# A change to a kernel

A Trainium2 kernel in raw Bass for eight cores. Each change is traced through the code before it is run; then its result is given, and at the end why.

## The kernel

This version passes the check below. Parts that the changes do not touch are left out, as marked.

~~~python
import numpy as np
import ml_dtypes
import concourse.bass as bass
import concourse.mybir as mybir
from concourse.bass_utils import run_bass_kernel_spmd
F32 = mybir.dt.float32
BF16 = mybir.dt.bfloat16
I32 = mybir.dt.int32
AF = mybir.ActivationFunctionType
ALU = mybir.AluOpType
AX = mybir.AxisListType.X
ts = bass.ts
ds = bass.ds
D = 1024
T = 2048
EC = 8
TTILES = 16
HP = 8
HID = 3072
HCH = 24
INV127 = 1.0 / 127.0
EPS = 1e-5
RING = 8
# ... lines 24 to 27 left out
             20: ("bb", 0)}
# ... lines 29 to 35 stand in the diff
def places(hp):
    return FF_COUNT[hp + 1] + len(aux_of(hp))
def place(hp, j):
    aux = aux_of(hp)
    if j in aux:
        return aux[j]
    return "f", sum(FF_COUNT[:hp + 1]) + j - sum(1 for a in aux if a < j)
# ... lines 43 to 47 left out
def count_units():
    unit, load_of, free_at, loads = {}, {}, [], []
    n = 0
    for hp in range(-1, HP):
        for j in range(places(hp)):
# ... lines 53 to 78 left out
            if kind in ("q", "k"):
                if i == 0:
                    loads.append((kind, hp + 1, 0))
                    free_at.append(None)
# ... lines 83 to 88 stand in the diff
def count_tanh(unit):
    fs = [f for f in range(288) if ff(f)[1] == "gate" or ff(f)[1:5:3] == ("down", 2)]
    return {f: n for n, f in enumerate(fs)}, [unit["f", f] for f in fs]
UNIT, LOAD_OF, FREE_AT, LOADS, NUNITS = count_units()
# ... lines 93 to 100 left out
    def place(self, name, shape, dtype, off):
        nbytes = int(np.prod(shape[1:])) * mybir.dt.size(dtype)
        off = int(off)
        assert off + nbytes <= self.size, (name, off, nbytes)
        assert off % 32 == 0, (name, off)
        return self.nc.alloc_sbuf_tensor_at(name, list(shape), dtype,
                                            offset=self.base + off)
# ... lines 108 to 113 left out
    nsel = np.zeros((128, 4, 8), dtype=np.float32)
# ... lines 115 to 131 left out
def build():
    nc = bass.Bass("TRN2", target_bir_lowering=False)
    def ext(name, shape, dtype=F32):
        return nc.dram_tensor(name, shape, dtype, kind="ExternalInput").ap()
# ... lines 136 to 142 stand in the diff
    Wo0_d = ext("Wo0b", [128, EC, D])
    bL0_d = ext("bL0", [128, 4, EC])
    wg_d = ext("wgb", [HCH, 128, EC, 128], I32)
    wu_d = ext("wub", [HCH, 128, EC, 128], I32)
# ... lines 147 to 154 stand in the diff
    bsel_d = ext("bsel", [8, D])
    w8_d = ext("w8", [1, 8])
# ... lines 157 to 162 stand in the diff
    C = make_constants()
    consts_dram = {k: nc.inline_tensor(v, k + "_c").ap() for k, v in C.items()}
    ident = nc.alloc_sbuf_tensor("ident", [128, 128], BF16)
    ones = nc.alloc_sbuf_tensor("ones", [128, 128], BF16)
    tri2 = nc.alloc_sbuf_tensor("tri2", [128, 2, 128], BF16)
    nsel = nc.alloc_sbuf_tensor("nsel", [128, 4, 8], BF16)
    ident8 = nc.alloc_sbuf_tensor("ident8", [8, 8], F32)
    ones8 = nc.alloc_sbuf_tensor("ones8", [8, 128], F32)
    half2 = nc.alloc_sbuf_tensor("half2", [128, 2], F32)
    neg1col = nc.alloc_sbuf_tensor("neg1col", [128, 1], F32)
    epscol = nc.alloc_sbuf_tensor("epscol", [128, 1], F32)
    bL0 = nc.alloc_sbuf_tensor("bL0_sb", [128, 4, EC], F32)
# ... lines 175 to 181 stand in the diff
    bst = nc.alloc_sbuf_tensor("bst", [128, 2, 2, 6], F32)
    mv = nc.alloc_sbuf_tensor("mv", [128, 2, 2], F32)
    rs0 = nc.alloc_sbuf_tensor("rs0", [128, 2, 2], F32)
# ... lines 185 to 194 left out
    KB = 1024
    ar = Arena(nc, 205 * KB)
    XN = ar.place("XN", [128, EC, T], BF16, 0)
    VX = ar.place("VX", [128, HP, TTILES, 2, 66], BF16, 32 * KB)
    oH = 65 * KB
    H = ar.place("H", [128, HCH, 1024], BF16, oH)
    WV0 = ar.place("WV0", [128, EC, D], BF16, oH)
    XL = ar.place("XL", [128, 4, D], F32, oH + 16 * KB)
# ... lines 203 to 208 left out
    for hp in range(1, HP):
        Y.append(ar.place(f"Y{hp}", [128, T], BF16, 32 * KB + (hp - 1) * 4224))
    WLAND = ar.place("WLAND", [128, 4, 512], F32, 165 * KB)
    WACC = ar.place("WACC", [128, 512], F32, 173 * KB)
    WMB = ar.place("WMB", [128, 2, 512], BF16, 175 * KB)
    YS = ar.place("YS", [128, 2, 2, 512], F32, 177 * KB)
    RB = ar.place("RB", [128, 2, 512], F32, 185 * KB)
    TH = ar.place("TH", [128, 2, 512], F32, 189 * KB)
# ... lines 217 to 256 stand in the diff
        return PS[:, i * 512 + lo:i * 512 + hi]
# ... lines 258 to 266 stand in the diff
    d_gsp = [sem(f"d_gsp{i}") for i in range(4)]
# ... lines 268 to 280 stand in the diff
    sqn, dgd, bpr, bsq, nb = sem("sqn"), sem("dgd"), sem("bpr"), sem("bsq"), sem("nb")
    s_mm, expd, msk, pv_mm, ys, rcp, y_n = (sem("s_mm"), sem("expd"), sem("msk"),
                                            sem("pv_mm"), sem("ys"), sem("rcp"),
                                            sem("y_n"))
    wmx = sem("wmx")
    l_sp, l_xp = sem("l_sp"), sem("l_xp")
    d_mm, d_ev, x1d, x1sq, st_mm = (sem("d_mm"), sem("d_ev"), sem("x1d"), sem("x1sq"),
                                    sem("st_mm"))
# ... lines 289 to 299 stand in the diff
    s1_mm, dist, e1, e2 = sem("s1_mm"), sem("dist"), sem("e1"), sem("e2")
    sum1_mm, rec1, pv1_mm, f_nrm, f_gate, x2d = (
        sem("sum1_mm"), sem("rec1"), sem("pv1_mm"), sem("f_nrm"), sem("f_gate"),
        sem("x2d"))
    fm = lambda ap: ap.rearrange("(c p) t -> p c t", p=128)
    POOL_OC = (3, 7)
    DVE_OC = (0, 1, 2, 4, 5, 6)
    w1 = lambda ap: ap.rearrange("(c p) f -> p c f", p=128)
    WSTEPS = [(c, half, k) for c in range(EC) for half in range(2) for k in range(8)]
    NG = HP * 20
    LAST_XN = max(UNIT["f", 144 + 95], UNIT["k", HP - 1, 3])
    def places_of(hp, i):
        n = places(hp)
# ... lines 313 to 318 stand in the diff
        for k in range(g % 20 + 1):
            n += GROUPS[k][1] >= 2 * GROUPS[k][0]
        return g // 20 * 8 + n
    def down_no(f):
# ... lines 323 to 345 stand in the diff
            if w >= 4:
# ... lines 347 to 370 left out
        def recips_in(yq):
# ... lines 372 to 376 left out
            if yq:
                e.wait_ge(y_n, yq)
            for a in range(2):
                e.dma_start(out=RB[0:64, a, :],
# ... lines 381 to 393 stand in the diff
                mix_land(s + 3)
# ... lines 395 to 400 left out
            if s < NG:
                for j in places_of(hp, i):
                    kind, f = place(hp, j)
                    if kind == "f" and ff(f)[1:5:3] == ("down", 2):
# ... lines 405 to 443 stand in the diff
                        ).then_inc(d_x2[oc], 16)
# ... lines 445 to 458 left out
    def run_gpsimd(e):
# ... lines 460 to 466 stand in the diff
            e.tensor_tensor(mxs[:, :], mxp[:, :], half2[:, :], ALU.pow).then_inc(bsq, 1)
# ... lines 468 to 501 stand in the diff
                    p = 2 * n + POOL_OC.index(oc)
                    if p:
                        e.wait_ge(l_xp, p)
                    e.tensor_tensor(TDP[:, :], X1[n % 2][:, oc, :], MB[:, :], ALU.subtract
                                    ).then_inc(l_sp, 1)
                    e.wait_ge(l_sp, p + 1)
                    e.wait_ge(l_rs, n + 1)
                    e.tensor_tensor(XN1[:, oc, ts(n, 512)], TDP[:, :], RSTD[:, :], ALU.mult
                                    ).then_inc(l_xp, 1)
                    continue
                d = 6 * n + DVE_OC.index(oc)
                if d >= 2:
# ... lines 514 to 520 stand in the diff
            t.wait_ge(nrm0, n + 1)
            if n >= 2:
                t.wait_ge(tr_cp, 2 * (n - 1))
            for c in range(EC):
# ... lines 525 to 543 stand in the diff
            else:
                t.wait_ge(f_ev, n - 1)
        def weights(hp, j):
            l = LOAD_OF[hp, j]
            t.wait_ge(d_ring[l % RING], 16 * (l // RING + 1))
            return WR[:, l % RING, :, :]
# ... lines 550 to 564 left out
        def spread(hp):
            n = UNIT["bb", hp, 0]
            t.wait_ge(dgd, 2 * (hp + 1))
            bank_for(n)
            t.matmul(BK(6 + n % 2, 0, 16), ones8[:, :], dg[:, :, :], start=True, stop=True
# ... lines 570 to 576 stand in the diff
                for c in range(EC):
# ... lines 578 to 583 stand in the diff
            W = weights(hp, j)
            n = UNIT["f", f if what != "down" else f - part + 2]
# ... lines 586 to 602 left out
        def side_work(hp, j):
# ... lines 604 to 608 left out
            elif kind == "bb":
# ... lines 610 to 615 stand in the diff
            hp, (qb, pr) = g // 20, GROUPS[g % 20]
# ... lines 617 to 628 left out
        def weighted(g):
# ... lines 630 to 635 left out
            for a in range(2):
                for rr in range(2):
                    kt = 2 * pr + rr
                    c = max(kt - 4 * qb, 0) * 128
                    mm = t.matmul(BK(4 + a, c, 512)[0:65, :], VX[:, hp, kt, a, 0:65],
# ... lines 641 to 656 stand in the diff
            hp, i = g // 20, g % 20
# ... lines 658 to 665 left out
        def norm_sums(r):
            n, oc = r // EC, r % EC
            t.wait_ge(x1sq, r + 1)
            if oc == 0:
                if n == 0:
                    t.wait_ge(ys, 8 * HP)
                elif n == 1:
                    t.wait_ge(f_ev, NUNITS)
                else:
                    t.wait_ge(l_var, n - 1)
            t.matmul(BK(4 + 2 * (n % 2)), ones[:, :], X1BF[:, r % 4, :],
                     start=(oc == 0), stop=(oc == EC - 1))
            t.matmul(BK(5 + 2 * (n % 2)), ones[:, :], X1SQ[:, r % 4, :],
                     start=(oc == 0), stop=(oc == EC - 1)).then_inc(st_mm, 1)
        for r in range(32):
            n, oc = r // EC, r % EC
            if oc == 0:
                t.wait_ge(y_n, 4 * (HP - 1) + n + 1)
            t.wait_ge(*((expd, 2 * NG) if r < 4 else (d_ev, r - 3)))
            for c in range(EC):
                mm = t.matmul(BK(r % 4), WO0[:, c, ts(oc, 128)], Y[c][:, ts(n, 512)],
                              start=(c == 0), stop=(c == EC - 1))
# ... lines 688 to 725 stand in the diff
            for tl in range(4):
                for j in range(EC):
                    mm = t.matmul(BK(6, n * 4 + tl, n * 4 + tl + 1),
                                  SQ1[:, j, ts(tl, 128)], ones[:, 0:1],
# ... lines 730 to 745 stand in the diff
            for j in range(EC):
                mm = t.matmul(BK(u % 4), XN1[:, j, ts(tt, 128)], WVO[:, j, ts(half, 512)],
# ... lines 748 to 752 left out
        for u in range(32):
            n, oc = u // EC, u % EC
            t.wait_ge(*((vo_ev, 29 + u) if u < 4 else (g1_ev, u - 3)))
            for j in range(EC):
                mm = t.matmul(BK(u % 4), WMX[:, j, ts(oc, 128)], XN1[:, j, ts(n, 512)],
                              start=(j == 0), stop=(j == EC - 1))
# ... lines 759 to 765 stand in the diff
# ... lines 766 to 789 left out
        for n in range(4):
            for oc in range(EC):
                if n < 3:
                    s_unit((n + 1) * TTILES + 2 * oc)
# ... lines 794 to 801 stand in the diff
                    mm.then_inc(sum1_mm, 1)
                p = n * EC + oc
                t.wait_ge(*((qsq_ev, 4) if p < 2 else (f_nrm, p - 1)))
                for kt in range(TTILES):
                    mm = t.matmul(BK(4 + p % 2), VO[:, kt, ts(oc, 128)], ET1[:, n % 2, kt, :],
# ... lines 807 to 815 stand in the diff
                v.wait_ge(rc0, n - 1)
            for h in range(2):
                op = v.bn_stats(bst[:, n % 2, h, :], XL[:, n % 4, ts(h, 512)])
            op.then_inc(st0, 1)
            v.wait_ge(st0, n + 1)
            v.bn_aggr(mv[:, n % 2, :], bst[:, n % 2, :, :]).then_inc(ag0, 1)
        def normalise(n):
# ... lines 823 to 827 left out
            v.tensor_scalar(XTOK[:, n % 2, :], XL[:, n % 4, :], mv[:, n % 2, 0:1],
                            rs0[:, n % 2, 1:2], ALU.subtract, ALU.mult).then_inc(nrm0, 1)
        moments(0)
        for n in range(TTILES):
# ... lines 832 to 838 stand in the diff
            v.wait_ge(f_mm, n + 1)
            if n == 0:
                v.wait_ge(d_m, 16)
# ... lines 842 to 887 left out
        def side_work(hp, j):
# ... lines 889 to 895 left out
            elif kind == "bo":
# ... lines 897 to 902 stand in the diff
            qb, pr = GROUPS[g % 20]
            v.wait_ge(expd, 2 * g + 2)
            for rr in range(2):
                r = 2 * pr + rr - 4 * qb
                blk = ET[:, g % 2, :, rr, ts(r, 128)]
# ... lines 908 to 915 stand in the diff
            if k == 7 and w >= 16:
                v.wait_ge(d_wpark, 16 * (w // 8 - 1))
            if k == 0:
                v.tensor_scalar(WACC[:, :], WLAND[:, w % 4, :], w8col[:, 0:1], None,
                                ALU.mult).then_inc(wmx, 1)
# ... lines 921 to 948 left out
        def gated(r):
# ... lines 950 to 952 left out
            if r == 0:
                v.wait_ge(f_ev, NUNITS)
            if r >= 2:
                v.wait_ge(x1d, r - 1)
            v.scalar_tensor_tensor(TS[:, r % 2, :], BK(r % 4), bop[:, oc:oc + 1],
                                   GB[n % 2][:, oc, :], ALU.add, ALU.mult).then_inc(d_ev, 1)
# ... lines 959 to 965 stand in the diff
            v.wait_ge(l_sq, n + 1)
            v.scalar_tensor_tensor(VAR[:, :], BK(5 + 2 * (n % 2)), 1.0 / D, VAR[:, :],
                                   ALU.mult, ALU.subtract).then_inc(l_var, 1)
# ... lines 969 to 992 left out
# ... lines 993 to 1003 stand in the diff
            n, oc = u // EC, u % EC
            v.wait_ge(k1_ev, u + 1)
            if n and oc == 0:
# ... lines 1007 to 1015 stand in the diff
            v.tensor_add(VO[:, tt, ts(half, 512)], BVOB[:, ts(half, 512)], BK(u % 4)
                         ).then_inc(vo_ev, 1)
        v.wait_ge(ksq_mm, 4)
        v.tensor_scalar_mul(nksq[:, :], BK(6, 0, TTILES), -1.0).then_inc(nksq_ev, 1)
# ... lines 1020 to 1051 left out
        for n in range(4):
            for oc in range(EC):
# ... lines 1054 to 1056 left out
                if oc == 0:
                    v.wait_ge(sum1_mm, n + 1)
# ... lines 1059 to 1065 stand in the diff
                         ).then_inc(sd0, 1)
        def turned(n):
            s.wait_ge(tr_mm, n + 1)
            for h in range(2):
# ... lines 1070 to 1090 stand in the diff
            n, tn = UNIT["f", f], TANH_NO[f]
            s.wait_ge(f_mm, n + 1)
            if tn >= 2:
                s.wait_ge(f_ev, TANH_UNIT[tn - 2] + 1)
            s.activation(TH[:, tn % 2, :], FB(n), AF.Tanh, scale=0.5 * INV127).then_inc(th, 1)
# ... lines 1096 to 1127 left out
        def moments(n):
            s.wait_ge(st_mm, EC * (n + 1))
            if n:
                s.wait_ge(l_sub, 6 * n)
                s.wait_ge(l_sp, 2 * n)
            s.activation(MB[:, :], BK(4 + 2 * (n % 2)), AF.Copy, scale=1.0 / D
                         ).then_inc(l_mb, 1)
            if n:
                s.wait_ge(l_ln, n)
                s.wait_ge(l_rs, n)
            s.activation(VAR[:, :], BK(4 + 2 * (n % 2)), AF.Square, scale=1.0 / D
                         ).then_inc(l_sq, 1)
        def roots(n):
            s.wait_ge(l_var, n + 1)
            s.activation(VAR[:, :], VAR[:, :], AF.Ln, bias=EPS).then_inc(l_ln, 1)
            s.wait_ge(l_ln, n + 1)
            if n:
                s.wait_ge(l_xn, 6 * n)
                s.wait_ge(l_xp, 2 * n)
            s.activation(RSTD[:, :], VAR[:, :], AF.Exp, scale=-0.5).then_inc(l_rs, 1)
        for i4 in range(4):
            s.wait_ge(d_gsp[i4], 16 * 8)
        for r in range(32):
            n, oc = r // EC, r % EC
            s.wait_ge(x1d, r + 1)
            if r >= 4:
                s.wait_ge(st_mm, r - 3)
            s.copy(X1BF[:, r % 4, :], X1[n % 2][:, oc, :])
            s.activation(X1SQ[:, r % 4, :], X1[n % 2][:, oc, :], AF.Square).then_inc(x1sq, 1)
            if n and oc == 2:
# ... lines 1158 to 1181 stand in the diff
            s.activation(G1[:, oc, ts(n, 512)], BK(u % 4), AF.Silu,
                         bias=bmixcol[:, oc:oc + 1]).then_inc(g1_ev, 1)
# ... lines 1184 to 1206 left out
def stage_inputs(inputs):
    def f32(name):
        return np.asarray(inputs[name], dtype=np.float32)
    def i32(name):
        return np.asarray(inputs[name], dtype=np.int32)
# ... lines 1212 to 1221 left out
    def blocks(w, nblk):
        return np.ascontiguousarray(
            w.reshape(nblk, 128, -1, 128).transpose(0, 3, 2, 1))
    def turned(w):
        return np.ascontiguousarray(w.reshape(D, EC, 128).transpose(2, 1, 0))
    shared = {
# ... lines 1228 to 1233 left out
        "wub": blocks(i32("L0_ffn_w_up"), HCH),
        "wdb": np.ascontiguousarray(
# ... lines 1236 to 1243 stand in the diff
        "bsel": bsel,
        "w8": w8,
    }
    in_maps = []
# ... lines 1248 to 1254 stand in the diff
def kernel(**inputs):
# ... lines 1256 to 1262 left out
~~~

## The check

Each version is built for the chip and then run in the instruction-level simulator with its race detector on. The run must end, and the outputs must be finite and agree with the reference within bounds. A version can fail by a data race, a semaphore race, a deadlock, NaN or inf, wrong values, a read of memory that it has not written, or a refusal by the build. The simulator fills memory that was never written with NaN and refuses most reads of bytes that still belong to an earlier tile. The race detector takes semaphore waits and drains, with what follows from them, as order. Queue order serves between TensorE's matmuls and transposes, except in the row-tile case below; on another engine it does not order a compute instruction's write after an earlier compute instruction's read, whatever the distance. It also counts as data races, when nothing orders them, two engines on one PSUM bank and 32-partition quadrant, reads included; two matmuls from different row tiles of one tiling mode into one bank and quadrant; and two Pool instructions in which different Q7 cores both read or both write the same 16 partitions, the cores being counted from each operand's start partition. A wait on an engine's compute instruction covers its earlier compute instructions. Most reads of SBUF or PSUM bytes last written under another tensor's name are refused, padding included.

## Change 1, to the kernel above

~~~diff
--- before.py
+++ after.py
@@ -29,7 +29,10 @@
 AUX_NEXT = {6: ("q", 0), 7: ("q", 1), 8: ("q", 2), 9: ("q", 3), 16: ("nq", 0),
             17: ("k", 0), 18: ("k", 1), 19: ("k", 2), 20: ("k", 3), 27: ("nk", 0),
             34: ("bb", 0)}
-AUX_LAST = {18: ("bo", 0)}
+AUX_LAST = {0: ("bm", 0), 7: ("bo", 0)}
+for _n, _j in enumerate((14, 15, 16, 17, 24, 25, 26, 27, 34, 35, 36, 37, 44, 45, 46, 47)):
+    AUX_LAST[_j] = ("wv", _n)
+AUX_LAST.update({48: ("vb", 0), 49: ("vb", 1)})
 FF_COUNT = (12, 36, 36, 36, 36, 36, 36, 30, 30)
 def aux_of(hp):
     return AUX_FIRST if hp < 0 else (AUX_NEXT if hp < HP - 1 else AUX_LAST)
@@ -83,6 +86,11 @@
                 load_of[hp, j] = len(loads) - 1
                 if i == 3:
                     free_at[-1] = n
+            if kind == "wv":
+                if i % 2 == 0:
+                    loads.append((kind, i // 2, 0))
+                    free_at.append(n + 1)
+                load_of[hp, j] = len(loads) - 1
             unit[kind, hp + 1, i] = n
             n += 1
     return unit, load_of, free_at, loads, n
@@ -136,7 +144,7 @@
     def internal(name, shape, dtype=F32):
         return nc.dram_tensor(name, shape, dtype, kind="Internal").ap()
     x_d = ext("x", [T, D])
-    xT_d = ext("xT", [D, T])
+    xT_d = ext("xTb", [4, 128, EC, 512])
     Wq0_d = ext("Wq0b", [HP, 128, EC, 128])
     Wk0_d = ext("Wk0b", [HP, 128, EC, 128])
     Wv0_d = ext("Wv0b", [128, EC, D])
@@ -147,8 +155,8 @@
     wd_d = ext("wdb", [EC, 3, 128, EC, 128], I32)
     Wq1_d = ext("Wq1", [D, D])
     Wk1_d = ext("Wk1", [D, D])
-    Wv1T_d = ext("Wv1T", [D, D])
-    Wo1_d = ext("Wo1", [D, D])
+    Wv1_d = ext("Wv1b", [EC, 128, EC, 128])
+    Wo1_d = ext("Wo1b", [2, 128, EC, 512])
     bL1_d = ext("bL1", [128, 4, EC])
     bo1_d = ext("bo1", [1, D])
     Wsel_d = ext("WselT", [EC, 128, 8, D])
@@ -157,6 +165,7 @@
     out_d = nc.dram_tensor("outT", [D, T], F32, kind="ExternalOutput").ap()
     x1park_d = internal("x1park", [4, 128, EC, 512])
     g_d = internal("gpark", [4, 128, EC, 512], BF16)
+    wvo_d = internal("wvo", [128, EC, D], BF16)
     wmix_d = internal("wmix", [128, EC, D], BF16)
     sum_d = internal("sums", [4 * HP, 1024])
     rec_d = internal("recs", [4 * HP, 1024])
@@ -175,7 +184,6 @@
     bL1 = nc.alloc_sbuf_tensor("bL1_sb", [128, 4, EC], F32)
     bvb = nc.alloc_sbuf_tensor("bvb", [128, EC], BF16)
     bop = nc.alloc_sbuf_tensor("bop", [128, EC], F32)
-    w8sb = nc.alloc_sbuf_tensor("w8sb", [1, 8], F32)
     w8col8 = nc.alloc_sbuf_tensor("w8col8", [8, 1], F32)
     w8col = nc.alloc_sbuf_tensor("w8col", [128, 8], F32)
     bmixcol = nc.alloc_sbuf_tensor("bmixcol", [128, EC], F32)
@@ -217,40 +225,41 @@
     PB = ar.place("PB", [128, 2, 512], BF16, 193 * KB)
     GT = ar.place("GT", [128, 4, 512], BF16, 195 * KB)
     SQN = ar.place("SQN", [128, 4, 512], BF16, 199 * KB)
+    BS8 = ar.place("BS8", [8, D], F32, 165 * KB)
+    BVOB = ar.place("BVOB", [128, D], F32, 173 * KB)
+    WOH = [ar.place("WOHa", [128, EC, 512], BF16, 129 * KB),
+           ar.place("WOHb", [128, EC, 512], BF16, 113 * KB)]
+    WVS = ar.place("WVS", [128, 4, 512], BF16, 199 * KB)
+    BVR = ar.place("BVR", [128, EC, 128], BF16, 203 * KB)
     WO0 = ar.place("WO0", [128, EC, D], BF16, 0)
     X1 = [ar.place("X1a", [128, EC, 512], F32, 16 * KB),
-          ar.place("X1b", [128, EC, 512], F32, 65 * KB)]
+          ar.place("X1b", [128, EC, 512], F32, 97 * KB)]
+    XN1 = ar.place("XN1", [128, EC, T], BF16, 65 * KB)
+    WK1 = [ar.place("WK1a", [128, 4, D], BF16, 113 * KB),
+           ar.place("WK1b", [128, 4, D], BF16, 129 * KB)]
     GB = [ar.place("GBa", [128, EC, 512], BF16, 165 * KB),
-          ar.place("GBb", [128, EC, 512], BF16, 145 * KB)]
+          ar.place("GBb", [128, EC, 512], BF16, 121 * KB)]
+    TD = ar.place("TD", [128, 2, 512], F32, 137 * KB)
+    TDP = ar.place("TDP", [128, 512], F32, 141 * KB)
+    RSTD = ar.place("RSTD", [128, 512], F32, 143 * KB)
     TS = ar.place("TS", [128, 2, 512], F32, 189 * KB)
     X1BF = ar.place("X1BF", [128, 4, 512], BF16, 193 * KB)
     X1SQ = ar.place("X1SQ", [128, 4, 512], BF16, 197 * KB)
+    VAR = ar.place("VAR", [128, 512], F32, 201 * KB)
     MB = ar.place("MB", [128, 512], F32, 203 * KB)
-    VAR = ar.place("VAR", [128, 512], F32, 201 * KB)
-    RSTD = ar.place("RSTD", [128, 512], F32, 159 * KB)
-    TD = ar.place("TD", [128, 2, 512], F32, 153 * KB)
-    TDP = ar.place("TDP", [128, 512], F32, 157 * KB)
     K1 = ar.place("K1", [128, EC, T], BF16, 0)
     VO = ar.place("VO", [128, TTILES, D], BF16, 32 * KB)
-    BO1 = ar.place("BO1", [1, D], F32, 61 * KB)
-    G1 = ar.place("G1", [128, EC, T], BF16, 65 * KB)
-    BS8 = ar.place("BS8", [8, D], F32, 65 * KB)
-    WV1T = ar.place("WV1T", [128, EC, D], BF16, 81 * KB)
-    WO1 = ar.place("WO1", [128, EC, D], BF16, 97 * KB)
+    ET1 = ar.place("ET1", [128, 2, TTILES, 512], BF16, 65 * KB)
     WQ1 = ar.place("WQ1", [128, EC, D], BF16, 97 * KB)
     X2 = ar.place("X2", [128, EC, 512], F32, 97 * KB)
-    XN1 = ar.place("XN1", [128, EC, T], BF16, 113 * KB)
-    ET1 = ar.place("ET1", [128, 2, TTILES, 512], BF16, 113 * KB)
+    G1 = ar.place("G1", [128, EC, T], BF16, 113 * KB)
     WVO = ar.place("WVO", [128, EC, D], BF16, 145 * KB)
     Q1 = ar.place("Q1", [128, EC, T], BF16, 145 * KB)
-    BVOB = ar.place("BVOB", [128, D], F32, 161 * KB)
-    WK1 = ar.place("WK1", [128, EC, D], BF16, 165 * KB)
-    WMX = ar.place("WMX", [128, EC, D], BF16, 181 * KB)
-    QSQB = ar.place("QSQB", [128, 4, 512], F32, 181 * KB)
-    FT = ar.place("FT", [128, 2, 512], F32, 189 * KB)
-    REC = ar.place("REC", [128, 2, 512], F32, 193 * KB)
+    WMX = ar.place("WMX", [128, EC, D], BF16, 177 * KB)
+    QSQB = ar.place("QSQB", [128, 4, 512], F32, 177 * KB)
+    FT = ar.place("FT", [128, 2, 512], F32, 185 * KB)
+    REC = ar.place("REC", [128, 2, 512], F32, 189 * KB)
     SQ1 = ar.place("SQ1", [128, EC, 512], BF16, 197 * KB)
-    BVR = ar.place("BVR", [128, EC, 128], BF16, 203 * KB)
     PS = nc.alloc_psum_tensor("PS", [128, 4096], F32)
     PS3 = PS[:, :].rearrange("p (b c) -> p b c", b=8)
     def BK(i, lo=0, hi=512):
@@ -258,9 +267,10 @@
     def FB(n):
         return BK(6 + n % 2)
     sem = nc.alloc_semaphore
-    d_const, d_m = sem("d_const"), sem("d_m")
+    d_const, d_m, d_first = sem("d_const"), sem("d_m"), sem("d_first")
     d_xl = [sem(f"d_xl{i}") for i in range(4)]
-    d_wv0, d_wo0 = sem("d_wv0"), sem("d_wo0")
+    d_wv0 = [sem("d_wv0a"), sem("d_wv0b")]
+    d_wo0 = sem("d_wo0")
     d_ring = [sem(f"d_ring{i}") for i in range(RING)]
     d_wland = [sem(f"d_wland{i}") for i in range(4)]
     d_wpark = sem("d_wpark")
@@ -268,13 +278,13 @@
     d_sum, d_sc, d_rc, d_rb = sem("d_sum"), sem("d_sc"), sem("d_rc"), sem("d_rb")
     d_x1 = [sem("d_x1a"), sem("d_x1b")]
     d_g = [sem("d_ga"), sem("d_gb")]
-    d_park = sem("d_park")
-    d_bs, d_bo1 = sem("d_bs"), sem("d_bo1")
-    d_w1k, d_w1v, d_w1o, d_w1q, d_wmx = (sem("d_w1k"), sem("d_w1v"), sem("d_w1o"),
-                                         sem("d_w1q"), sem("d_wmx"))
+    d_park = [sem("d_parka"), sem("d_parkb")]
+    d_bs, d_bvb, d_woh = sem("d_bs"), sem("d_bvb"), [sem("d_woha"), sem("d_wohb")]
+    d_wvs, d_wvo = [sem(f"d_wvs{i}") for i in range(4)], sem("d_wvo")
+    d_w1k, d_w1q, d_wmx = sem("d_w1k"), sem("d_w1q"), sem("d_wmx")
     d_x2 = [sem(f"d_x2_{i}") for i in range(EC)]
     d_out = [sem("d_out0"), sem("d_out1")]
-    vones, w8_mm, w8_cp, bvb_cp = sem("vones"), sem("w8_mm"), sem("w8_cp"), sem("bvb_cp")
+    vones, bvb_cp = sem("vones"), sem("bvb_cp")
     st0, ag0, sd0, rc0, nrm0 = sem("st0"), sem("ag0"), sem("sd0"), sem("rc0"), sem("nrm0")
     tr_mm, tr_cp, v_mm, v_cp = sem("tr_mm"), sem("tr_cp"), sem("v_mm"), sem("v_cp")
     f_mm, f_ev, th = sem("f_mm"), sem("f_ev"), sem("th")
@@ -289,11 +299,9 @@
     l_mb, l_sq, l_var, l_ln, l_rs, l_sub, l_xn = (sem("l_mb"), sem("l_sq"), sem("l_var"),
                                                   sem("l_ln"), sem("l_rs"), sem("l_sub"),
                                                   sem("l_xn"))
-    bmix_mm, bmix_cp, bvr = sem("bmix_mm"), sem("bmix_cp"), sem("bvr")
+    bvr = sem("bvr")
     k1_mm, k1_ev, k1_sq, ksq_mm, nksq_ev = (sem("k1_mm"), sem("k1_ev"), sem("k1_sq"),
                                             sem("ksq_mm"), sem("nksq_ev"))
-    wvo_mm, wvo_ev, bvo_mm, bvo_ev = (sem("wvo_mm"), sem("wvo_ev"), sem("bvo_mm"),
-                                      sem("bvo_ev"))
     vo_mm, vo_ev, g1_mm, g1_ev = sem("vo_mm"), sem("vo_ev"), sem("g1_mm"), sem("g1_ev")
     q1_mm, q1_ev, q1_sq, qsq_mm, qsq_ev = (sem("q1_mm"), sem("q1_ev"), sem("q1_sq"),
                                            sem("qsq_mm"), sem("qsq_ev"))
@@ -313,6 +321,11 @@
         return range(i * n // 20, (i + 1) * n // 20)
     def block_end(yq):
         return yq // 4 * 20 + LAST_OF_QB[yq % 4]
+    V_ORDER = ([(n, h) for h in range(2) for n in range(4)]
+               + [(n, h) for n in range(4, TTILES) for h in range(2)])
+    TURN_AT = {0: 1, 1: 2, 2: 3, 7: 4}
+    for n in range(4, TTILES - 1):
+        TURN_AT[2 * n] = n + 1
     BLOCK_AT = {block_end(yq): yq for yq in range(4 * HP)}
     def diagonal(g):
         n = 0
@@ -323,23 +336,22 @@
         hf, _, oc, b, _ = ff(f)
         return hf * 16 + oc * 2 + b
     def run_sync(e):
-        for t in range(3):
+        for t in range(4):
             e.dma_start(out=XL[:, t, :], in_=x_d[ts(t, 128), :]).then_inc(d_xl[t], 16)
-        for dst, key in ((ident, "ident_bf"), (ones, "ones_bf"),
-                         (tri2, "tri2_bf"), (nsel, "nsel_bf"),
+        for t in range(4, TTILES):
+            e.wait_ge(nrm0, t - 3)
+            e.dma_start(out=XL[:, t % 4, :], in_=x_d[ts(t, 128), :]
+                        ).then_inc(d_xl[t % 4], 16)
+        for dst, key in ((ones, "ones_bf"), (tri2, "tri2_bf"), (nsel, "nsel_bf"),
                          (ident8, "ident8_f32"), (ones8, "ones8_f32"), (half2, "half2"),
-                         (neg1col, "neg1col"), (epscol, "epscol")):
+                         (neg1col, "neg1col")):
             e.dma_start(out=dst[:], in_=consts_dram[key]).then_inc(d_const, 16)
         e.dma_start(out=bL0[:], in_=bL0_d).then_inc(d_const, 16)
         e.dma_start(out=bL1[:], in_=bL1_d).then_inc(d_const, 16)
-        e.dma_start(out=w8sb[:], in_=w8_d).then_inc(d_const, 16)
+        e.dma_start(out=w8col[:], in_=w8_d[0, :].partition_broadcast(128)
+                    ).then_inc(d_const, 16)
         e.dma_start(out=w8col8[:], in_=w8_d.rearrange("o k -> k o"),
                     allow_slow_non_contiguous=True).then_inc(d_const, 16)
-        for t in range(3, TTILES):
-            if t >= 4:
-                e.wait_ge(nrm0, t - 3)
-            e.dma_start(out=XL[:, t % 4, :], in_=x_d[ts(t, 128), :]
-                        ).then_inc(d_xl[t % 4], 16)
         e.dma_start(out=M[:, :], in_=consts_dram["M"]).then_inc(d_m, 16)
         def mix_land(w):
             c, half, k = WSTEPS[w]
@@ -381,13 +393,19 @@
                             in_=rec_d[yq, ts(a, 512)].partition_broadcast(64)
                             ).then_inc(d_rb, 16)
         def load_x1(n):
-            e.dma_start(out=X1[n % 2][:], in_=fm(xT_d)[:, :, ts(n, 512)]
-                        ).then_inc(d_x1[n % 2], 16)
+            for q in range(4):
+                e.dma_start(out=X1[n % 2][:, 2 * q:2 * q + 2, :],
+                            in_=xT_d[n, :, 2 * q:2 * q + 2, :]).then_inc(d_x1[n % 2], 16)
+        def merged_spill(n):
+            half, dc = n % 2, n // 2
+            e.wait_ge(f_ev, UNIT["wv", HP, n] + 1)
+            e.dma_start(out=wvo_d[:, dc, ts(half, 512)], in_=WVS[:, n % 4, :]
+                        ).then_inc(d_wvs[n % 4], 16)
         def load_g(n):
             e.dma_start(out=GB[n % 2][:], in_=g_d[n]).then_inc(d_g[n % 2], 16)
         for w in range(3):
             mix_land(w)
-        pending = None
+        pending, merged = None, []
         for s in range(NG + 6):
             hp, i = s // 20, s % 20
             if s + 3 < 128:
@@ -405,39 +423,50 @@
                         if pending is not None:
                             gate_spill(pending)
                         pending = f
+                    if kind == "wv":
+                        merged.append(f)
+                while len(merged) > 1:
+                    merged_spill(merged.pop(0))
+            if s == 130:
+                e.wait_ge(d_wpark, 16 * 16)
+                e.dma_start(out=BS8[:], in_=bsel_d).then_inc(d_bs, 16)
+                e.dma_start(out=BVOB[:], in_=bo1_d[0, :].partition_broadcast(128)
+                            ).then_inc(d_bvb, 16)
             if s == 141:
                 e.wait_ge(f_mm, LAST_XN + 1)
                 load_x1(0)
-                e.wait_ge(d_wpark, 16 * 16)
+            if s == 146:
+                e.wait_ge(f_ev, UNIT["bm", HP, 0] + 1)
                 for i4 in range(4):
                     e.wait_ge(d_gsp[i4], 16 * 4)
                 load_g(0)
-            if s == NG - 1:
+            if s == NG:
                 gate_spill(pending)
+                merged_spill(merged.pop(0))
                 e.wait_ge(f_mm, NUNITS)
                 load_x1(1)
-                load_g(1)
-                e.wait_ge(pv_mm, NG)
-                e.dma_start(out=BO1[:], in_=bo1_d).then_inc(d_bo1, 16)
                 for i4 in range(4):
                     e.wait_ge(d_gsp[i4], 16 * 8)
+                load_g(1)
         for n in range(4):
             e.wait_ge(x1d, EC * (n + 1))
-            e.dma_start(out=x1park_d[n], in_=X1[n % 2][:]).then_inc(d_park, 16)
+            e.dma_start(out=x1park_d[n], in_=X1[n % 2][:]).then_inc(d_park[n % 2], 16)
             if n < 2:
                 e.wait_ge(d_ev, EC * (n + 1))
                 load_g(n + 2)
                 e.wait_ge(x1sq, EC * (n + 1))
                 e.wait_ge(l_sub, 6 * (n + 1))
                 e.wait_ge(l_sp, 2 * (n + 1))
-                e.wait_ge(d_park, 16 * (n + 1))
+                e.wait_ge(d_park[n], 16)
                 load_x1(n + 2)
-        e.wait_ge(l_xn, 24)
-        e.wait_ge(l_xp, 8)
+            if n == 2:
+                for i in range(4):
+                    e.wait_ge(d_wvs[i], 16 * 4)
+                e.dma_start(out=WVO[:], in_=wvo_d).then_inc(d_wvo, 16)
+        e.wait_ge(y_n, 4 * HP)
+        e.wait_ge(x1sq, 32)
+        e.wait_ge(st_mm, 32)
         e.dma_start(out=WMX[:], in_=wmix_d).then_inc(d_wmx, 16)
-        e.wait_ge(x1sq, 32)
-        e.wait_ge(d_park, 64)
-        e.dma_start(out=BS8[:], in_=bsel_d).then_inc(d_bs, 16)
         e.wait_ge(q1_mm, 32)
         for oc in range(EC):
             e.dma_start(out=X2[:, oc, :], in_=x1park_d[0, :, oc, :]
@@ -460,7 +489,7 @@
         def ring_load(l):
             what, c, part = LOADS[l]
             src = {"q": lambda: Wq0_d[c], "k": lambda: Wk0_d[c], "gate": lambda: wg_d[c],
-                   "up": lambda: wu_d[c], "down": lambda: wd_d[c, part]}[what]()
+                   "up": lambda: wu_d[c], "wv": lambda: Wv1_d[c], "down": lambda: wd_d[c, part]}[what]()
             e.dma_start(out=WR[:, l % RING, :, :], in_=src).then_inc(d_ring[l % RING], 16)
         def guard(hp):
             e.wait_ge(bpr, hp + 1)
@@ -468,34 +497,49 @@
             e.wait_ge(bsq, hp + 1)
             e.tensor_scalar(negB[:, 2 * hp:2 * hp + 2], mxs[:, :], -0.125, None, ALU.mult
                             ).then_inc(nb, 1)
-        for c in range(EC):
-            e.dma_start(out=WV0[:, c, :], in_=Wv0_d[:, c, :]).then_inc(d_wv0, 16)
-        for l in range(RING):
-            ring_load(l)
+        for half in range(2):
+            e.dma_start(out=WV0[:, :, ts(half, 512)], in_=Wv0_d[:, :, ts(half, 512)]
+                        ).then_inc(d_wv0[half], 16)
         for hp in range(HP):
             op = e.memset(VX[:, hp, :, :, 64:66], 1.0)
         op.then_inc(vones, 1)
-        e.wait_ge(d_const, 16 * 13)
-        hp, wo0 = 0, False
+        e.wait_ge(v_mm, 16)
+        for l in range(RING):
+            ring_load(l)
+        e.wait_ge(d_const, 16 * 11)
+        def merge_load(i):
+            if i < 4:
+                e.wait_ge(f_mm, LAST_XN + 1)
+                e.dma_start(out=WO0[:, 2 * i:2 * i + 2, :], in_=Wo0_d[:, 2 * i:2 * i + 2, :]
+                            ).then_inc(d_wo0, 16)
+            elif i < 6:
+                e.wait_ge(f_ev, UNIT["k", HP - 1, 3] + 1)
+                c = 4 * (i - 4)
+                e.dma_start(out=WOH[0][:, c:c + 4, :], in_=Wo1_d[0, :, c:c + 4, :]
+                            ).then_inc(d_woh[0], 16)
+            else:
+                e.wait_ge(s_mm, 20 * (HP - 1))
+                c = 4 * (i - 6)
+                e.dma_start(out=WOH[1][:, c:c + 4, :], in_=Wo1_d[1, :, c:c + 4, :]
+                            ).then_inc(d_woh[1], 16)
+        hp, extra = 0, 0
         for l in range(RING, len(LOADS)):
             free = FREE_AT[l - RING]
             if hp < HP and free > UNIT["bb", hp, 0]:
                 guard(hp)
                 hp += 1
-            if free > LAST_XN and not wo0:
-                e.wait_ge(f_mm, LAST_XN + 1)
-                e.dma_start(out=WO0[:], in_=Wo0_d).then_inc(d_wo0, 16)
-                wo0 = True
+            if extra < 8 and free > (LAST_XN if extra < 6 else UNIT["bm", HP, 0]):
+                merge_load(extra)
+                extra += 1
             e.wait_ge(f_mm, free + 1)
             ring_load(l)
+        assert extra == 8 and hp == HP
         e.wait_ge(f_mm, NUNITS)
-        e.dma_start(out=WV1T[:], in_=w1(Wv1T_d)).then_inc(d_w1v, 16)
-        e.dma_start(out=WO1[:], in_=w1(Wo1_d)).then_inc(d_w1o, 16)
+        e.wait_ge(x1d, 8)
+        for h in range(2):
+            e.dma_start(out=WK1[h][:], in_=w1(Wk1_d)[:, 4 * h:4 * h + 4, :]
+                        ).then_inc(d_w1k, 16)
         for n in range(4):
-            if n == 3:
-                e.wait_ge(y_n, 4 * HP)
-                e.wait_ge(d_ev, 24)
-                e.dma_start(out=WK1[:], in_=w1(Wk1_d)).then_inc(d_w1k, 16)
             e.wait_ge(l_mb, n + 1)
             for oc in range(EC):
                 if oc in POOL_OC:
@@ -514,7 +558,9 @@
                     e.wait_ge(l_xn, d - 1)
                 e.tensor_tensor(TD[:, d % 2, :], X1[n % 2][:, oc, :], MB[:, :], ALU.subtract
                                 ).then_inc(l_sub, 1)
-        e.wait_ge(bvo_mm, 2)
+        e.wait_ge(d_park[1], 32)
+        e.wait_ge(x1sq, 32)
+        e.wait_ge(l_sub, 24)
         e.dma_start(out=WQ1[:], in_=w1(Wq1_d)).then_inc(d_w1q, 16)
     def run_tensor(t):
         def turn(n):
@@ -525,19 +571,16 @@
                 mm = t.matmul(BK(2 * (n % 2) + c // 4, c % 4 * 128, c % 4 * 128 + 128),
                               XTOK[:, n % 2, ts(c, 128)], ident[:, :], start=True, stop=True)
             mm.then_inc(tr_mm, 1)
-        def values(n):
+        def values(u):
+            n, half = V_ORDER[u]
             t.wait_ge(tr_cp, 2 * (n + 1))
-            for half in range(2):
-                u = 2 * n + half
-                if u >= 4:
-                    t.wait_ge(v_cp, u - 3)
-                if u == 3:
-                    t.wait_ge(w8_cp, 1)
-                for c in range(EC):
-                    mm = t.matmul(BK(4 + u % 4), XN[:, c, ts(n, 128)],
-                                  WV0[:, c, ts(half, 512)], start=(c == 0),
-                                  stop=(c == EC - 1))
-                mm.then_inc(v_mm, 1)
+            if u >= 4:
+                t.wait_ge(v_cp, u - 3)
+            for c in range(EC):
+                mm = t.matmul(BK(4 + u % 4), XN[:, c, ts(n, 128)],
+                              WV0[:, c, ts(half, 512)], start=(c == 0),
+                              stop=(c == EC - 1))
+            mm.then_inc(v_mm, 1)
         def bank_for(n):
             if n < 2:
                 t.wait_ge(v_cp, 32)
@@ -570,7 +613,7 @@
                      ).then_inc(f_mm, 1)
         def output_bias():
             n = UNIT["bo", HP, 0]
-            t.wait_ge(d_wo0, 16)
+            t.wait_ge(d_wo0, 64)
             t.wait_ge(bvb_cp, 1)
             bank_for(n)
             for oc in range(EC):
@@ -578,6 +621,31 @@
                     mm = t.matmul(BK(6 + n % 2, oc, oc + 1), WO0[:, c, ts(oc, 128)],
                                   bvb[:, c:c + 1], start=(c == 0), stop=(c == EC - 1),
                                   skip_group_check=True)
+            mm.then_inc(f_mm, 1)
+        def mixed_bias():
+            n = UNIT["bm", HP, 0]
+            t.wait_ge(d_bs, 16)
+            bank_for(n)
+            for oc in range(EC):
+                mm = t.matmul(BK(6 + n % 2, oc, oc + 1), BS8[0:8, ts(oc, 128)],
+                              w8col8[0:8, 0:1], start=True, stop=True, skip_group_check=True)
+            mm.then_inc(f_mm, 1)
+        def merged(hp, j, i):
+            n = UNIT["wv", HP, i]
+            W = weights(hp, j)
+            t.wait_ge(d_woh[i % 2], 32)
+            bank_for(n)
+            for c in range(EC):
+                mm = t.matmul(FB(n), W[:, c, :], WOH[i % 2][:, c, :], start=(c == 0),
+                              stop=(c == EC - 1))
+            mm.then_inc(f_mm, 1)
+        def merged_bias(half):
+            n = UNIT["vb", HP, half]
+            t.wait_ge(bvr, 1)
+            bank_for(n)
+            for c in range(EC):
+                mm = t.matmul(FB(n), BVR[:, c, :], WOH[half][:, c, :], start=(c == 0),
+                              stop=(c == EC - 1))
             mm.then_inc(f_mm, 1)
         def feed_forward(hp, j, f):
             hf, what, c, b, part = ff(f)
@@ -610,6 +678,12 @@
                 spread(hp + 1)
             elif kind == "bo":
                 output_bias()
+            elif kind == "bm":
+                mixed_bias()
+            elif kind == "wv":
+                merged(hp, j, i)
+            elif kind == "vb":
+                merged_bias(i)
             else:
                 norms(UNIT[kind, hp + 1, 0], 8 * (hp + 1) + (4 if kind == "nq" else 8))
         def scores(g):
@@ -641,16 +715,16 @@
                                   ET[:, g % 2, a, rr, c:512], start=(kt == 0),
                                   stop=(kt == 4 * qb + 3), skip_group_check=True)
             mm.then_inc(pv_mm, 1)
-        t.wait_ge(d_const, 16 * 13)
-        t.matmul(BK(7, 0, 8), ones8[0:1, :], w8sb[0:1, :], start=True, stop=True
-                 ).then_inc(w8_mm, 1)
+        t.wait_ge(d_first, 32)
         turn(0)
-        t.wait_ge(d_wv0, 16 * EC)
+        for u in range(32):
+            if u in TURN_AT:
+                turn(TURN_AT[u])
+            if u == 0 or u == 4:
+                t.wait_ge(d_wv0[u // 4], 16)
+            values(u)
         t.wait_ge(vones, 1)
-        for n in range(TTILES):
-            if n + 1 < TTILES:
-                turn(n + 1)
-            values(n)
+        t.wait_ge(d_const, 16 * 11)
         for j in range(places(-1)):
             side_work(-1, j)
         for g in range(NG):
@@ -688,38 +762,18 @@
             mm.then_inc(d_mm, 1)
             if r >= 3:
                 norm_sums(r - 3)
-        def wvo_unit(w):
-            dc, half = w // 2, w % 2
-            t.wait_ge(*((d_ev, 29 + w) if w < 4 else (wvo_ev, w - 3)))
-            for j in range(EC):
-                mm = t.matmul(BK(w % 4), WV1T[:, j, ts(dc, 128)], WO1[:, j, ts(half, 512)],
-                              start=(j == 0), stop=(j == EC - 1))
-            mm.then_inc(wvo_mm, 1)
-        t.wait_ge(d_w1v, 16)
-        t.wait_ge(d_w1o, 16)
-        for w in range(16):
-            wvo_unit(w)
-            if w < 3:
-                norm_sums(29 + w)
-        t.wait_ge(bvr, 1)
-        t.wait_ge(d_bo1, 16)
-        t.wait_ge(l_var, 3)
-        for b in range(2):
-            for j in range(EC):
-                t.matmul(BK(4 + b), BVR[:, j, :], WO1[:, j, ts(b, 512)],
-                         start=(j == 0), stop=False)
-            t.matmul(BK(4 + b), ones8[0:1, :], BO1[0:1, ts(b, 512)],
-                     start=False, stop=True).then_inc(bvo_mm, 1)
         def k1_block(n):
             t.wait_ge(l_xn, 6 * (n + 1))
             t.wait_ge(l_xp, 2 * (n + 1))
             for oc in range(EC):
                 u = n * EC + oc
-                t.wait_ge(*((wvo_ev, 13 + u) if u < 4 else (k1_ev, u - 3)))
+                t.wait_ge(*((d_ev, 29 + u) if u < 4 else (k1_ev, u - 3)))
                 for j in range(EC):
-                    mm = t.matmul(BK(u % 4), WK1[:, j, ts(oc, 128)], XN1[:, j, ts(n, 512)],
+                    mm = t.matmul(BK(u % 4), WK1[j // 4][:, j % 4, ts(oc, 128)], XN1[:, j, ts(n, 512)],
                                   start=(j == 0), stop=(j == EC - 1))
                 mm.then_inc(k1_mm, 1)
+                if u < 3:
+                    norm_sums(29 + u)
         def k_squares(n):
             t.wait_ge(k1_sq, EC * (n + 1))
             t.wait_ge(l_var, 4)
@@ -730,16 +784,12 @@
                                   start=(j == 0), stop=(j == EC - 1),
                                   skip_group_check=True)
             mm.then_inc(ksq_mm, 1)
-        t.wait_ge(d_w1k, 16)
+        t.wait_ge(d_w1k, 32)
         for n in range(4):
             k1_block(n)
             if n:
                 k_squares(n - 1)
-        t.wait_ge(d_bs, 16)
-        for oc in range(EC):
-            mm = t.matmul(BK(7, oc, oc + 1), BS8[0:8, ts(oc, 128)], w8col8[0:8, 0:1],
-                          start=True, stop=True, skip_group_check=True)
-        mm.then_inc(bmix_mm, 1)
+        t.wait_ge(d_wvo, 16)
         for u in range(32):
             tt, half = u // 2, u % 2
             t.wait_ge(*((k1_ev, 29 + u) if u < 4 else (vo_ev, u - 3)))
@@ -759,7 +809,8 @@
             mm.then_inc(g1_mm, 1)
         def q_squares(n):
             t.wait_ge(q1_sq, EC * (n + 1))
-            t.wait_ge(*((bvo_ev, 2) if n < 2 else (qsq_ev, n - 1)))
+            if n >= 2:
+                t.wait_ge(qsq_ev, n - 1)
             for j in range(EC):
                 mm = t.matmul(BK(4 + n % 2), ones[:, :], SQ1[:, j, :],
                               start=(j == 0), stop=(j == EC - 1))
@@ -794,8 +845,8 @@
                     s_unit((n + 1) * TTILES + 2 * oc + 1)
                 if oc == 0:
                     t.wait_ge(e2, TTILES * (n + 1))
-                    t.wait_ge(*((rec1, n - 1) if n >= 2 else (nksq_ev, 1) if n == 0
-                                else (bmix_cp, 1)))
+                    if n != 1:
+                        t.wait_ge(*((rec1, n - 1) if n else (nksq_ev, 1)))
                     for kt in range(TTILES):
                         mm = t.matmul(BK(6 + n % 2), ones[:, :], ET1[:, n % 2, kt, :],
                                       start=(kt == 0), stop=(kt == TTILES - 1))
@@ -807,9 +858,6 @@
                                   start=(kt == 0), stop=(kt == TTILES - 1))
                 mm.then_inc(pv1_mm, 1)
     def run_vector(v):
-        v.wait_ge(d_const, 16 * 13)
-        v.wait_ge(w8_mm, 1)
-        v.tensor_copy(w8col[:], BK(7, 0, 8)).then_inc(w8_cp, 1)
         def moments(n):
             v.wait_ge(d_xl[n % 4], 16 * (n // 4 + 1))
             if n >= 2:
@@ -832,7 +880,11 @@
             if n + 1 < TTILES:
                 moments(n + 1)
             normalise(n)
+        v.wait_ge(d_const, 16 * 11)
         v.tensor_copy(bvb[:, :], bL0[:, 2, :]).then_inc(bvb_cp, 1)
+        for j in range(EC):
+            op = v.tensor_scalar(BVR[:, j, :], ones[:, :], bL1[:, 2, j:j + 1], None, ALU.mult)
+        op.then_inc(bvr, 1)
         def project(hp, kind, b):
             n = UNIT[kind, hp, b]
             i = 0 if kind == "q" else 1
@@ -897,6 +949,21 @@
                 n = UNIT["bo", HP, 0]
                 v.wait_ge(f_mm, n + 1)
                 v.tensor_add(bop[:, :], bL0[:, 3, :], BK(6 + n % 2, 0, EC)).then_inc(f_ev, 1)
+            elif kind == "bm":
+                n = UNIT["bm", HP, 0]
+                v.wait_ge(f_mm, n + 1)
+                v.tensor_copy(bmixcol[:, :], BK(6 + n % 2, 0, EC)).then_inc(f_ev, 1)
+            elif kind == "wv":
+                n = UNIT["wv", HP, i]
+                v.wait_ge(f_mm, n + 1)
+                if i >= 4:
+                    v.wait_ge(d_wvs[i % 4], 16 * (i // 4))
+                v.tensor_copy(WVS[:, i % 4, :], FB(n)).then_inc(f_ev, 1)
+            elif kind == "vb":
+                n = UNIT["vb", HP, i]
+                v.wait_ge(f_mm, n + 1)
+                v.wait_ge(d_bvb, 16)
+                v.tensor_add(BVOB[:, ts(i, 512)], BVOB[:, ts(i, 512)], FB(n)).then_inc(f_ev, 1)
             else:
                 norms(hp + 1, kind)
         def mask(g):
@@ -908,8 +975,6 @@
                 v.tensor_mul(blk, blk, tri2[:, :, :]).then_inc(msk, 1)
         def mix_step(w):
             c, half, k = WSTEPS[w]
-            if w == 0:
-                v.wait_ge(w8_cp, 1)
             v.wait_ge(d_wland[w % 4], 16 * (w // 4 + 1))
             if w:
                 v.wait_ge(wmx, w)
@@ -959,7 +1024,7 @@
         def residual(r):
             n, oc = r // EC, r % EC
             v.wait_ge(d_ev, r + 1)
-            v.wait_ge(d_x1[n % 2], 16 * (n // 2 + 1))
+            v.wait_ge(d_x1[n % 2], 64 * (n // 2 + 1))
             v.scalar_tensor_tensor(X1[n % 2][:, oc, :], TS[:, r % 2, :], 0.5 * INV127,
                                    X1[n % 2][:, oc, :], ALU.mult, ALU.add).then_inc(x1d, 1)
         def variance(n):
@@ -993,11 +1058,6 @@
         variance(3)
         for i in range(6):
             scale(3, i)
-        v.wait_ge(l_sp, 8)
-        v.wait_ge(l_sub, 24)
-        for j in range(EC):
-            op = v.tensor_scalar(BVR[:, j, :], ones[:, :], bL1[:, 2, j:j + 1], None, ALU.mult)
-        op.then_inc(bvr, 1)
         v.wait_ge(l_xn, 24)
         v.wait_ge(l_xp, 8)
         for u in range(32):
@@ -1007,9 +1067,7 @@
                 v.wait_ge(ksq_mm, n)
             v.tensor_mul(SQ1[:, oc, :], K1[:, oc, ts(n, 512)], K1[:, oc, ts(n, 512)]
                          ).then_inc(k1_sq, 1)
-        v.wait_ge(bmix_mm, 1)
-        v.tensor_copy(bmixcol[:, :], BK(7, 0, EC)).then_inc(bmix_cp, 1)
-        v.wait_ge(bvo_ev, 2)
+        v.wait_ge(f_ev, NUNITS)
         for u in range(32):
             tt, half = u // 2, u % 2
             v.wait_ge(vo_mm, u + 1)
@@ -1059,7 +1117,9 @@
                     v.reciprocal(REC[:, n % 2, :], BK(6 + n % 2)).then_inc(rec1, 1)
                 final(n, oc)
     def run_scalar(s):
-        s.wait_ge(d_const, 16 * 13)
+        s.dma_start(out=epscol[:], in_=consts_dram["epscol"]).then_inc(d_first, 16)
+        s.dma_start(out=ident[:], in_=consts_dram["ident_bf"]).then_inc(d_first, 16)
+        s.wait_ge(d_first, 32)
         def deviation(n):
             s.wait_ge(ag0, n + 1)
             s.activation(rs0[:, n % 2, 0:1], mv[:, n % 2, 1:2], AF.Sqrt, bias=EPS
@@ -1070,21 +1130,24 @@
                 s.copy(XN[:, 4 * h:4 * h + 4, ts(n, 128)],
                        BK(2 * (n % 2) + h).rearrange("p (c k) -> p c k", c=4)
                        ).then_inc(tr_cp, 1)
-        def values(n):
-            for half in range(2):
-                u = 2 * n + half
-                s.wait_ge(v_mm, u + 1)
-                s.copy(VX[:, 4 * half:4 * half + 4, n, :, 0:64],
-                       BK(4 + u % 4).rearrange("p (h a k) -> p h a k", h=4, a=2)
-                       ).then_inc(v_cp, 1)
+        def values(u):
+            n, half = V_ORDER[u]
+            s.wait_ge(v_mm, u + 1)
+            s.copy(VX[:, 4 * half:4 * half + 4, n, :, 0:64],
+                   BK(4 + u % 4).rearrange("p (h a k) -> p h a k", h=4, a=2)
+                   ).then_inc(v_cp, 1)
         deviation(0)
-        for n in range(TTILES):
-            if n + 1 < TTILES:
-                deviation(n + 1)
-            turned(n)
-            if n:
-                values(n - 1)
-        values(TTILES - 1)
+        deviation(1)
+        turned(0)
+        for u in range(32):
+            if u in TURN_AT:
+                if TURN_AT[u] + 1 < TTILES:
+                    deviation(TURN_AT[u] + 1)
+                turned(TURN_AT[u])
+            if u:
+                values(u - 1)
+        values(31)
+        s.wait_ge(d_const, 16 * 11)
         def feed_forward(f):
             if f not in TANH_NO:
                 return
@@ -1158,24 +1221,17 @@
                 moments(n - 1)
             if n and oc == 3:
                 roots(n - 1)
-        moments(3)
-        roots(3)
-        for w in range(16):
-            s.wait_ge(wvo_mm, w + 1)
-            if w == 8:
-                s.wait_ge(l_xn, 24)
-                s.wait_ge(l_xp, 8)
-            s.copy(WVO[:, w // 2, ts(w % 2, 512)], BK(w % 4)).then_inc(wvo_ev, 1)
-        for b in range(2):
-            s.wait_ge(bvo_mm, b + 1)
-            s.copy(BVOB[:, ts(b, 512)], BK(4 + b)).then_inc(bvo_ev, 1)
-        s.wait_ge(d_park, 64)
+        s.wait_ge(d_park[0], 32)
         for u in range(32):
             n, oc = u // EC, u % EC
             s.wait_ge(k1_mm, u + 1)
             s.activation(K1[:, oc, ts(n, 512)], BK(u % 4), AF.Identity,
                          bias=bL1[:, 1, oc:oc + 1]).then_inc(k1_ev, 1)
-        s.wait_ge(bmix_cp, 1)
+            if u == 4:
+                moments(3)
+            if u == 5:
+                roots(3)
+        s.wait_ge(f_ev, NUNITS)
         for u in range(32):
             n, oc = u // EC, u % EC
             s.wait_ge(g1_mm, u + 1)
@@ -1236,8 +1292,9 @@
             i32("L0_ffn_w_down").reshape(EC, 128, 3, EC, 128).transpose(0, 2, 4, 3, 1)),
         "Wq1": np.ascontiguousarray(f32("L1_attn_Wq")),
         "Wk1": np.ascontiguousarray(f32("L1_attn_Wk")),
-        "Wv1T": np.ascontiguousarray(f32("L1_attn_Wv").T),
-        "Wo1": np.ascontiguousarray(f32("L1_attn_Wo")),
+        "Wv1b": blocks(f32("L1_attn_Wv"), EC),
+        "Wo1b": np.ascontiguousarray(
+            f32("L1_attn_Wo").reshape(EC, 128, 2, 512).transpose(2, 1, 0, 3)),
         "bL1": bias_pack("L1_attn_bq", "L1_attn_bk", "L1_attn_bv", "L1_attn_bo"),
         "bo1": np.ascontiguousarray(f32("L1_attn_bo")).reshape(1, D),
         "WselT": np.ascontiguousarray(Wsel.transpose(2, 0, 1)).reshape(EC, 128, 8, D),
@@ -1248,7 +1305,8 @@
     for c in range(8):
         m = dict(shared)
         m["x"] = np.ascontiguousarray(np.asarray(x[c], dtype=np.float32))
-        m["xT"] = np.ascontiguousarray(np.asarray(x[c], dtype=np.float32).T)
+        m["xTb"] = np.ascontiguousarray(
+            np.asarray(x[c], dtype=np.float32).reshape(4, 512, EC, 128).transpose(0, 3, 2, 1))
         in_maps.append(m)
     return in_maps
 _NC_CACHE = {}
~~~

### Trace

1. Hunks in order.
- AUX_LAST: adds "bm", sixteen "wv" and two "vb" units to head pair 7. `count_units` gives one ring load per pair of "wv".
- DRAM: `xTb`, `Wv1b`, `Wo1b` reblocked; `wvo_d` added; `w8sb` dropped.
- Arena: BS8 165K, BVOB 173K, WOH 129K/113K, WVS 199K, BVR 203K. X1b, XN1, WK1, GBb, TD, TDP, RSTD, ET1, G1, WMX and others move.
- Semaphores: d_first, split d_wv0 and d_park, d_bvb, d_woh, d_wvs, d_wvo; the wvo/bvo/bmix ones go.
- Sync: XL loads first, four-part `load_x1`, `merged_spill`, BS8/BVOB loads at s=130, WVO reload.
- Pool: WV0 by halves, `merge_load`, WK1 and WQ1 loads.
- TensorE: reordered values, new side units, K1 straight after the residual loop.
- Vector and Scalar: BVR early, "bm"/"wv"/"vb" evictions, values order, `moments(3)`/`roots(3)` inside the K1 loop.
- Host: matching reblocked inputs.

2. Does d_const still count right? Seven constants (ones, tri2, nsel, ident8, ones8, half2, neg1col), bL0, bL1, w8col, w8col8 make 11; the waits are `16 * 11`. ident and epscol arrive on d_first, 32. Both close.

3. Does the values order deadlock? `TURN_AT` is {0:1, 1:2, 2:3, 7:4, 8:5, 10:6, ..., 28:15}; V_ORDER reaches n=4 at u=8. TensorE: turn(0); u=0 turn(1); u=2 turn(3) with tr_cp 4; u=7 turn(4) with tr_cp 6. Scalar: deviations 0, 1, turned(0), then at u=2 deviation(4), turned(3), values(1). deviation(4) needs ag0 5, which comes from moments(4) before normalise(3) on Vector; deviation(3) was issued at u=1, so nothing circles. At u=7 TensorE wants v_cp 4, and Scalar has issued values 0 to 5 before its u=7. The last trips are u=28, turn 15, then values(31). Closed.

4. Does head pair 7 add up? Places: 30 f, 1 bm, 1 bo, 16 wv, 2 vb = 50, so j=48, 49 are the vb units. Between aux runs lie six f (j 1-6, 8-13, 18-23, 28-33, 38-43), one oc of two b and three parts; f=258 starts at 144+96+18, a whole oc. No accumulation is split. "wv" pairs are adjacent in j, so `free_at.append(n + 1)` names the second user. Fine.

5. Can `merge_load` starve or hang? The first six calls want f_mm LAST_XN+1 while `free > LAST_XN`; the last two want s_mm 140 and are tried only past "bm" in head pair 7. The lines incrementing s_mm are left out, so its count per group cannot be formed. TensorE waits 64 on d_wo0 (four DMAs) and 32 on each d_woh (two DMAs). No cycle is visible.

6. Moved buffers. WK1a/b lie over WOHb/WOHa: Pool waits f_mm NUNITS, so TensorE's "vb" reads are over. XN1 at 65K lies over H, same wait. WQ1 over X1b waits d_park[1] 32, x1sq 32, l_sub 24, and Pool has already waited l_sp 8. BS8/BVOB overwrite WLAND/WACC/WMB after d_wpark 256; GBa overwrites BS8 after the f_ev of "bm". WMX over YS, RB and TS waits y_n 32 and x1sq 32. All close.

7. K1 over X1a (16-32K): Scalar waits d_park[0] 32. At u=4 it writes K1 oc 4, bytes 16-17K, X1a oc 0, before `moments(3)` waits l_sub 18. Could Pool's n=2 subtract still read oc 0? k1_mm 5 follows norm_sums(31), hence x1sq 32 and x1d 32; Vector's scale(2,0) sits in the same residual loop, whose interleave is left out. This stays undecided but looks ordered. From u=5 `moments(3)` covers it.

8. moments(3) needs st_mm 32; norm_sums 29 to 31 follow k1 units 0 to 2 on TensorE, and Scalar reaches `moments(3)` after u=4. No deadlock. Banks 4-7 later: q_squares and sum1 lean on l_var 4 in k_squares. Closed.

9. WVS at 199-203K, slots of 1K. SQN lay there earlier; "wv" writes wait f_mm, past TensorE's norm reads. Afterwards X1SQ (197-201K) and VAR (201-203K) cover it: X1SQ slot 2 is WVS slot 0, X1SQ slot 3 is WVS slot 1, VAR is WVS slots 2 and 3.
The reader is the spill: `in_=WVS[:, n % 4, :]` then `.then_inc(d_wvs[n % 4], 16)`. Who waits for it? Vector: `if i >= 4: v.wait_ge(d_wvs[i % 4], 16 * (i // 4))`, at most 48 at i=12 to 15, so spills 12-15 are not covered. Sync: `e.wait_ge(d_wvs[i], 16 * 4)` at n=2, after x1d 24.

10. When are spills 12-15 issued? j=44, 45, 46, 47 hold them. Slot 18 covers j 45-46, so s=158 issues spills 12 and 13; s=159 issues 14; `merged_spill(merged.pop(0))` at s=160 issues 15. Scalar's r=2 writes X1SQ slot 2 at 199K after `x1d` 3 and `d_gsp[i4], 16 * 8`. x1d 3 comes from residual(2), fed by d_ev, d_x1[0] (loaded at s=141), and TensorE on y_n 29.

11. Does any of these imply spill 12 complete? d_gsp 128 counts the gate spills; the last one is issued by sync at s=160, after spill 12. But it is another DMA: the Trainium skill's DMA page says completion is not FIFO per issuing engine, and that a dependent access must wait on the first DMA's own semaphore. A gate spill's completion proves only itself. Spill 15 is issued even after that gate spill; VAR at moments(0), r=10, has only st_mm 8 and residual waits on d_x1[1], again other DMAs. VX, YS and y_n chains carry d_sum and d_rb, not d_wvs. Left-out lines are unchanged and d_wvs is a new name, so no wait hides there.

12. The suspicion holds: ACT writes of X1SQ slots 2, 3 and VAR are unordered against the DMA reads of WVS from spills 12-15. Sync's wait at n=2 comes too late to guard r=2.

13. WVO reload: sync waits all d_wvs at 64 before reading `wvo_d`, so the DRAM side is ordered. BVR at 203K is overwritten by MB after st_mm 8, which follows "vb" on TensorE. Closed.

14. Weighing: nothing found stops the build or hangs. The missing order between the last merged spills and Scalar's X1SQ and VAR writes stands on every schedule as an absent semaphore path, though the bytes may happen to survive. The forecast is a data race.

Verdict before the run: it fails with a data race (chance of passing: 13 in 100).

### Result

The version passed the check. It also gave the right result on a Trainium2 chip.

## Why change 1 passed

A near version deadlocked:

~~~text
DeadlockException: Deadlock detected!
simulate(): machine quiescent with 5 timeline(s) still parked — deadlock:
  Core 0: DVE waits for SP, SP waits for DVE.
  Core 0: DVE is stuck at I-12298 (EventSemaphore, just before kernel.py:961): d_wvs0 (Sem141) is 64 and must be >= 80. SP I-861 (DMACopy, kernel.py:402) would add 16, but comes 7 instructions after I-854, where SP is stuck; 3 more instructions would add to it.
  Core 0: SP is stuck at I-854 (EventSemaphore, just before kernel.py:386): rcp (Sem181) is 30 and must be >= 31. DVE I-12301 (Reciprocal, kernel.py:992) would add 1, but comes 3 instructions after I-12298, where DVE is stuck; 1 more instruction would add to it.
[cut]
~~~

From that version to this one:

~~~diff
--- before.py
+++ after.py
@@ -230,5 +230,5 @@
     WOH = [ar.place("WOHa", [128, EC, 512], BF16, 129 * KB),
            ar.place("WOHb", [128, EC, 512], BF16, 113 * KB)]
-    WVS = ar.place("WVS", [128, 2, 512], BF16, 199 * KB)
+    WVS = ar.place("WVS", [128, 4, 512], BF16, 199 * KB)
     BVR = ar.place("BVR", [128, EC, 128], BF16, 203 * KB)
     WO0 = ar.place("WO0", [128, EC, D], BF16, 0)
@@ -281,5 +281,5 @@
     d_park = [sem("d_parka"), sem("d_parkb")]
     d_bs, d_bvb, d_woh = sem("d_bs"), sem("d_bvb"), [sem("d_woha"), sem("d_wohb")]
-    d_wvs, d_wvo = [sem("d_wvs0"), sem("d_wvs1")], sem("d_wvo")
+    d_wvs, d_wvo = [sem(f"d_wvs{i}") for i in range(4)], sem("d_wvo")
     d_w1k, d_w1q, d_wmx = sem("d_w1k"), sem("d_w1q"), sem("d_wmx")
     d_x2 = [sem(f"d_x2_{i}") for i in range(EC)]
@@ -400,6 +400,6 @@
             half, dc = n % 2, n // 2
             e.wait_ge(f_ev, UNIT["wv", HP, n] + 1)
-            e.dma_start(out=wvo_d[:, dc, ts(half, 512)], in_=WVS[:, n % 2, :]
-                        ).then_inc(d_wvs[n % 2], 16)
+            e.dma_start(out=wvo_d[:, dc, ts(half, 512)], in_=WVS[:, n % 4, :]
+                        ).then_inc(d_wvs[n % 4], 16)
         def load_g(n):
             e.dma_start(out=GB[n % 2][:], in_=g_d[n]).then_inc(d_g[n % 2], 16)
@@ -461,6 +461,6 @@
                 load_x1(n + 2)
             if n == 2:
-                e.wait_ge(d_wvs[0], 16 * 8)
-                e.wait_ge(d_wvs[1], 16 * 8)
+                for i in range(4):
+                    e.wait_ge(d_wvs[i], 16 * 4)
                 e.dma_start(out=WVO[:], in_=wvo_d).then_inc(d_wvo, 16)
         e.wait_ge(y_n, 4 * HP)
@@ -957,7 +957,7 @@
                 n = UNIT["wv", HP, i]
                 v.wait_ge(f_mm, n + 1)
-                if i >= 2:
-                    v.wait_ge(d_wvs[i % 2], 16 * (i // 2))
-                v.tensor_copy(WVS[:, i % 2, :], FB(n)).then_inc(f_ev, 1)
+                if i >= 4:
+                    v.wait_ge(d_wvs[i % 4], 16 * (i // 4))
+                v.tensor_copy(WVS[:, i % 4, :], FB(n)).then_inc(f_ev, 1)
             elif kind == "vb":
                 n = UNIT["vb", HP, i]
~~~

The tightest place is the `WVS` ring between Vector and sync. Sync keeps one unit back (`while len(merged) > 1`), and earlier in its stream it waits for Vector's reciprocals. In head pair 7, slot 14 covers j 35 and 36, units 9 and 10, so sync issues spills 8 and 9 only there.

With two slots, unit 10 waits `d_wvs[0]` at 16 * 5 = 80, which needs spill 8. The message shows exactly this: `d_wvs0` is 64, SP is stuck before I-861 on `rcp` >= 31, and DVE's Reciprocal I-12301 lies behind its own wait I-12298. I-861 is spill 8: the count of 64 stands for spills 0, 2, 4 and 6, and the three more are spills 10, 12 and 14.

With `WVS[:, i % 4, :]` and `if i >= 4`, unit 10 needs only spill 6, issued at slot 11. The closest pairs are units 7, 11 and 15 (slots 11, 15, 19) against spills 3, 7 and 11 (slots 9, 13, 17), two slots apart. The rule, from code and message, is that a slot's release must be issued before any sync wait on work behind the reuse.

The reuse of `WVS` under `X1SQ` and `VAR` is likely ordered by later full-width DMAs. The run names no pair there. The chip run gave the right result.

The trace in hindsight. Step 11 went wrong: "A gate spill's completion proves only itself." The DMA page's warning concerns a later k = 1 DMA after a k = 16 one. The same paragraph says each increment lands only after every earlier write of that SDMA engine, so a later k = 16 DMA's full count covers earlier ones of the same queue. Assuming the left-out gate spill is a 128-partition DMA on sync's queue, as its call suggests, `s.wait_ge(d_gsp[i4], 16 * 8)` covers spills 12 to 14, issued before the last `gate_spill(pending)`. Spill 15 precedes `load_x1(1)`, and `residual` waits 64 on `d_x1[1]` before x1d 11, which Scalar needs before `VAR` is first written at r=10. Step 12 falls with it, and so does the race named in step 14.

Step 9 quoted `if i >= 4` but never compared reuse slots with spill issue slots, although step 10 counted issue slots for units 12 to 15. The real hazard therefore went untested, and step 14's "nothing found ... hangs" rested on no such check.

Step 5 also misread `merge_load`. Only its first four calls wait for `f_mm` at `LAST_XN + 1`; calls 4 and 5 wait for `f_ev` at `UNIT["k", HP - 1, 3] + 1`. Step 1 lists `w8sb` under DRAM, though it was an SBUF tensor. Neither slip changes the forecast.

To carry over. When a change adds a ring drained by a queue that lags one item and also waits on the producer, list the step that issues each release against the step that reuses the slot. Before calling a buffer reuse a DMA race, check whether a later awaited DMA of the same queue, on the same SDMA engines, at equal k, already covers the earlier one.
